# A change to a kernel

A Trainium2 kernel in Tile for eight cores. Each change is traced through the code before it is run; then its result is given, and at the end why.

## The inputs

From the reference program:

~~~python
kernel_name = 'mk_recurrent_d1_jaxref_r8_281d79'
~~~

The reference program's inputs, by name, type and shape, before any split over the cores:

~~~text
L0_attn_x: bfloat16 [16, 256, 128]
L0_attn_Wq: bfloat16 [128, 128]
L0_attn_Aq: bfloat16 [128, 8]
L0_attn_Bq: bfloat16 [8, 128]
L0_attn_Wk: bfloat16 [128, 128]
L0_attn_Ak: bfloat16 [128, 8]
L0_attn_Bk: bfloat16 [8, 128]
L0_attn_Wv: bfloat16 [128, 128]
L0_attn_Av: bfloat16 [128, 8]
L0_attn_Bv: bfloat16 [8, 128]
L0_attn_Wp: bfloat16 [128, 128]
L0_ffn_W1: bfloat16 [8, 128, 512]
L0_ffn_b1: bfloat16 [8, 512]
L0_ffn_W2: bfloat16 [8, 512, 128]
L0_ffn_b2: bfloat16 [8, 128]
L0_ffn_Wr: bfloat16 [128, 8]
L0_ffn_br: bfloat16 [8]
~~~

## The kernel

This version passes the check below.

~~~python
import numpy as np
import ml_dtypes
import concourse.bass as bass
import concourse.tile as tile
from concourse import mybir
from concourse.libnrt import PhysicalAddress, get_dma_mask_from_physical, logical_to_physical_core_id
BF = mybir.dt.bfloat16
F16 = mybir.dt.float16
F32 = mybir.dt.float32
ACTF = mybir.ActivationFunctionType
OP = mybir.AluOpType
AX = mybir.AxisListType
NEG = -1.0e30
MROW = 11
MSC = 64.0
def input_shard_spec():
    return {"L0_attn_x": (("core_a", "core_b", "hbm"), None, None)}
def _bc(ap, axis, n):
    shape = list(ap.shape)
    shape[axis] = n
    return ap.broadcast_to(shape)
def _consts():
    ident = np.eye(128)
    mask = np.where(np.arange(128)[None, :] > np.arange(128)[:, None], NEG, 0.0)
    jt = np.zeros((128, 256))
    for p in range(128):
        if p % 32 in (8, 9, 10):
            jt[p] = np.arange(256)
        if p % 32 == MROW:
            jt[p] = MSC
    start = 2.0 ** (-(2.0 ** (-(4 - 3))))
    slopes = [np.float32(start * start**i) for i in range(16)]
    al = np.zeros((128, 4), np.float32)
    for g in range(4):
        for r in range(4):
            s = np.float32(slopes[4 * g + r])
            for k in range(3):
                part = np.float32(s.astype(ml_dtypes.bfloat16))
                al[32 * r + 8 + k, g] = -part
                s = np.float32(s - part)
    rank = np.tile(8.0 - np.arange(8), (128, 1))
    return (
        np.concatenate([ident, al, rank], axis=1).astype(ml_dtypes.bfloat16),
        np.concatenate([jt, mask, mask.T], axis=1).astype(ml_dtypes.bfloat16),
    )
def kernel(tc, ins, outs):
    nc = tc.nc
    x_d = ins["L0_attn_x"]
    out = outs[0]
    ca_np, cb_np = _consts()
    ca_d = nc.inline_tensor(ca_np, name="ca")
    cb_d = nc.inline_tensor(cb_np, name="cb")
    with (
        tc.sbuf_pool(name="s", bufs=1) as s,
        tc.sbuf_pool(name="w", bufs=2) as w,
        tc.psum_pool(name="pa", bufs=2) as pa,
        tc.psum_pool(name="pf", bufs=2) as pf,
        tc.psum_pool(name="py", bufs=1) as py,
        tc.psum_pool(name="pm", bufs=1) as pm,
    ):
        x = s.tile([128, 2, 2, 128], BF, name="x")
        ca = s.tile([128, 140], BF, name="ca")
        cb = s.tile([128, 512], BF, name="cb")
        la = s.tile([128, 3, 32], BF, name="la")
        lb = s.tile([128, 128], BF, name="lb")
        wqkv = s.tile([128, 3, 128], BF, name="wqkv")
        wp = s.tile([128, 128], BF, name="wp")
        wr = s.tile([128, 8], BF, name="wr")
        br = s.tile([128, 8], BF, name="br")
        b1 = s.tile([8, 512], BF, name="b1")
        b2 = s.tile([8, 128], BF, name="b2")
        w1 = s.tile([128, 8, 512], BF, name="w1")
        w2 = s.tile([128, 8, 4, 128], BF, name="w2")
        nc.vector.memset(la[:], 0.0)
        nc.sync.dma_start(out=x[:], in_=x_d[:, :, :].rearrange("b (p c) d -> p b c d", c=2))
        nc.scalar.dma_start(out=ca[:], in_=ca_d[:, :])
        for i, n in enumerate("qkv"):
            (nc.sync, nc.sync, nc.scalar)[i].dma_start(out=la[:, i, 0:8], in_=ins["L0_attn_A" + n][:, :])
            nc.gpsimd.dma_start(out=lb[32 * i : 32 * i + 8, :], in_=ins["L0_attn_B" + n][:, :])
        for i, n in enumerate("qkv"):
            (nc.scalar, nc.sync, nc.sync)[i].dma_start(out=wqkv[:, i], in_=ins["L0_attn_W" + n][:, :])
        nc.sync.dma_start(out=wr[:], in_=ins["L0_ffn_Wr"][:, :])
        nc.sync.dma_start(out=cb[:], in_=cb_d[:, :])
        nc.gpsimd.dma_start(out=br[:], in_=_bc(ins["L0_ffn_br"][:].unsqueeze(0), 0, 128))
        nc.sync.dma_start(out=b1[:], in_=ins["L0_ffn_b1"][:, :])
        nc.sync.dma_start(out=wp[:], in_=ins["L0_attn_Wp"][:, :])
        for h in range(2):
            es = slice(4 * h, 4 * h + 4)
            nc.sync.dma_start(out=w1[:, es], in_=ins["L0_ffn_W1"][es].rearrange("e d h -> d e h"))
            nc.sync.dma_start(out=w2[:, es], in_=ins["L0_ffn_W2"][es].rearrange("e (p c) d -> p e c d", c=4))
        nc.sync.dma_start(out=b2[:], in_=ins["L0_ffn_b2"][:, :])
        ident = ca[:, 0:128]
        alb = ca[:, 128:132]
        rank = ca[:, 132:140]
        jt = cb[:, 0:256]
        mask2 = _bc(cb[:, 256:384].unsqueeze(1), 1, 2)
        maskT2 = _bc(cb[:, 384:512].unsqueeze(1), 1, 2)
        tiny = s.tile([128, 4], F32, name="tiny")
        mhalf = s.tile([128, 4], F32, name="mhalf")
        wz = s.tile([128, 512], BF, name="wz")
        every = [s.tile([128, 7, 256], BF, name=f"every{b}") for b in range(2)]
        nc.vector.memset(tiny[:], 1.0)
        nc.vector.memset(wz[:], 0.0)
        tiny3 = s.tile([128, 4], F32, name="tiny3")
        nc.scalar.activation(tiny3[:], tiny[:], ACTF.Exp)
        nc.gpsimd.memset(mhalf[:], -0.5)
        psel = s.tile([128, 16, 32], BF, name="psel")
        nc.vector.memset(psel[:], 0.0)
        nc.vector.memset(every[0][:], 0.0)
        nc.vector.memset(every[1][:, 3:7], 0.0)
        nc.gpsimd.memset(every[1][:, 0:3], 0.0)
        ones = s.tile([128, 128], BF, name="ones")
        nc.gpsimd.memset(ones[:], 1.0)
        nc.gpsimd.tensor_copy(psel[:, :, 0:8], ident.rearrange("p (h d) -> p h d", d=8))
        psel = psel[:].rearrange("p h d -> p (h d)")
        nm = [s.tile([128, 4, 32], BF, name=f"nm{i}") for i in range(2)]
        mT = [s.tile([128, 128], F16, name=f"mT{i}") for i in range(8)]
        for i in range(2):
            nc.gpsimd.memset(nm[i][:], 0.0)
        v1 = s.tile([128, 4, 16, 9], F16, name="v1")
        pz = py.tile([128, 512], F32, name="pz", tag="y")
        for _ in range(7):
            nc.tensor.matmul(pz[:], wz[:, 0:128], wz[:], start=True, stop=True)
        al = s.tile([128, 4], F32, name="al")
        st = s.tile([128, 4, 6], F32, name="st")
        mv = s.tile([128, 4, 2], F32, name="mv")
        ve = s.tile([128, 4], F32, name="ve")
        rstd = s.tile([128, 4], F32, name="rstd")
        nmr = s.tile([128, 1], F32, name="nmr")
        xn = s.tile([128, 4, 128], F16, name="xn")
        xc = x[:].rearrange("p b c d -> p (b c) d")
        aT = s.tile([96, 128], BF, name="aT")
        xT = s.tile([128, 4, 128], BF, name="xT")
        we = s.tile([128, 3, 128], F16, name="we")
        wqT = s.tile([128, 512], F16, name="wqT")
        wkT = s.tile([128, 512], F16, name="wkT")
        wvT = s.tile([128, 128], F16, name="wvT")
        xnT = s.tile([128, 2, 256], F16, name="xnT")
        xnT2 = xnT[:].rearrange("d b t -> d (b t)")
        wpT = s.tile([128, 128], BF, name="wpT")
        lg = s.tile([128, 5, 8], F32, name="lg")
        lgc = s.tile([128, 4, 8], F32, name="lgc")
        lmx = s.tile([128, 4], F32, name="lmx")
        eqm = s.tile([128, 4, 8], F32, name="eqm")
        idx = s.tile([128, 4], BF, name="idx")
        idxb = s.tile([128, 2, 256], BF, name="idxb")
        b1T = s.tile([128, 4, 8], F32, name="b1T")
        qT = [s.tile([128, 2, 256], F16, name=f"qT{g}") for g in range(4)]
        kT = [s.tile([128, 2, 256], F16, name=f"kT{g}") for g in range(4)]
        with tc.manual_schedule(
            engines={mybir.EngineType.PE, mybir.EngineType.DVE, mybir.EngineType.Activation, mybir.EngineType.Pool}
        ):
            for c in range(4):
                nc.vector.bn_stats(st[:, c], xc[:, c])
            for c in range(4):
                nc.vector.bn_aggr(mv[:, c], st[:, c])
            nc.vector.tensor_scalar(ve[:], mv[:, :, 1], 1e-5, None, OP.add)
            nc.gpsimd.tensor_tensor(rstd[:], ve[:], mhalf[:], OP.pow)
            nc.vector.tensor_copy(al[:], alb)
            paT = pf.tile([96, 128], BF, name="paT", tag="f")
            nc.tensor.transpose(paT[:], la[:].rearrange("p n r -> p (n r)"), ident)
            nc.scalar.activation(aT[:], paT[:], ACTF.Copy, scale=2.0)
            pt = pf.tile([128, 4, 128], BF, name="pt", tag="f")
            for c in range(4):
                nc.tensor.transpose(pt[:, c], xc[:, c], ident)
            nc.scalar.copy(xT[:], pt[:])
            pab = pa.tile([128, 2, 512], F32, name="pab", tag="a")
            pav = pm.tile([128, 128], F32, name="pav", tag="m")
            for i in range(3):
                dst = pab[:, i, 0:128] if i < 2 else pav[:]
                nc.tensor.matmul(dst, aT[32 * i : 32 * i + 8, :], lb[32 * i : 32 * i + 8, :], start=True, stop=True)
            nc.vector.tensor_tensor(we[:, 0:2], pab[:, :, 0:128], wqkv[:, 0:2], OP.add)
            pwq = pf.tile([128, 512], F32, name="pwq", tag="f")
            nc.tensor.matmul(pwq[:], we[:, 0], psel, start=True, stop=True)
            pwk = pf.tile([128, 512], F32, name="pwk", tag="f")
            nc.tensor.matmul(pwk[:], we[:, 1], psel, start=True, stop=True)
            prl = pa.tile([128, 2, 512], F32, name="prl", tag="a")
            rl = prl[:, 0, 0:40].rearrange("p (n e) -> p n e", e=8)
            for c in range(4):
                nc.tensor.matmul(rl[:, c], xT[:, c], wr[:], start=True, stop=True)
            nc.tensor.matmul(rl[:, 4], ones[:], wr[:], start=True, stop=True)
            nc.vector.scalar_tensor_tensor(nmr[:], mv[:, 3:4, 0], -1.0, rstd[:, 3:4], OP.mult, OP.mult)
            nc.scalar.activation(xn[:, 3], xc[:, 3], ACTF.Identity, bias=nmr[:], scale=rstd[:, 3:4])
            for c in range(3):
                nc.vector.tensor_scalar(xn[:, c], xc[:, c], mv[:, c, 0:1], rstd[:, c : c + 1], OP.subtract, OP.mult)
            nc.vector.tensor_tensor(we[:, 2], pav[:], wqkv[:, 2], OP.add)
            ptn0 = py.tile([128, 2, 128], F32, name="ptn0", tag="y")
            ptn1 = pm.tile([128, 2, 128], F32, name="ptn1", tag="m")
            for c in range(2):
                nc.tensor.matmul(ptn0[:, c], xn[:, c], ident, start=True, stop=True)
            nc.tensor.matmul(ptn1[:, 1], xn[:, 3], ident, start=True, stop=True)
            nc.tensor.matmul(ptn1[:, 0], xn[:, 2], ident, start=True, stop=True)
            nc.scalar.activation(wqT[:], pwq[:], ACTF.Copy, scale=1.0 / np.sqrt(8.0))
            nc.vector.tensor_copy(wkT[:], pwk[:])
            nc.scalar.copy(xnT[:, 0].rearrange("d (p c) -> d p c", c=2), ptn0[:].rearrange("d c p -> d p c"))
            nc.vector.tensor_copy(xnT[:, 1].rearrange("d (p c) -> d p c", c=2), ptn1[:].rearrange("d c p -> d p c"))
            nc.scalar.copy(lg[:], rl)
            nc.gpsimd.tensor_tensor(lgc[:], _bc(mv[:, :, 0:1], 2, 8), _bc(lg[:, 4:5], 1, 4), OP.mult)
            nc.gpsimd.tensor_tensor(lgc[:], lg[:, 0:4], lgc[:], OP.subtract)
            nc.gpsimd.tensor_tensor(lgc[:], lgc[:], _bc(rstd[:].unsqueeze(2), 2, 8), OP.mult)
            nc.gpsimd.tensor_tensor(lgc[:], lgc[:], _bc(br[:].unsqueeze(1), 1, 4), OP.add)
            nc.gpsimd.memset(v1[:], 1.0)
            def qk(g):
                pool, tag = ((pf, "f"), (pf, "f")) if g % 2 == 0 else ((py, "y"), (pm, "m")), None
                (p0, t0), (p1, t1) = pool
                pq = p0.tile([128, 512], F32, name="pq", tag=t0)
                pk = p1.tile([128, 512], F32, name="pk", tag=t1)
                nc.tensor.matmul(pq[:], wqT[:, g * 128 : g * 128 + 128], xnT2, start=True, stop=True)
                nc.tensor.matmul(pk[:], wkT[:, g * 128 : g * 128 + 128], xnT2, start=True, stop=True)
                nc.scalar.activation(
                    qT[g][:].rearrange("p b t -> p (b t)"), pq[:], ACTF.Identity, bias=al[:, g : g + 1]
                )
                nc.vector.tensor_tensor(
                    kT[g][:], pk[:].rearrange("p (b t) -> p b t", b=2), _bc(jt.unsqueeze(1), 1, 2), OP.add
                )
            qk(0)
            nc.vector.tensor_reduce(lmx[:], lgc[:], axis=AX.X, op=OP.max)
            nc.vector.tensor_tensor(eqm[:], lgc[:], _bc(lmx[:].unsqueeze(2), 2, 8), OP.is_equal)
            nc.gpsimd.tensor_tensor(eqm[:], eqm[:], _bc(rank.unsqueeze(1), 1, 4), OP.mult)
            qk(1)
            nc.vector.tensor_reduce(idx[:], eqm[:], axis=AX.X, op=OP.max)
            pwv = pa.tile([128, 2, 512], F32, name="pwv", tag="a")
            nc.tensor.matmul(pwv[:, 0, 0:128], we[:, 2], ident, start=True, stop=True)
            b1v = b1[:].rearrange("e (p c) -> e p c", c=4)
            for c in range(4):
                nc.tensor.matmul(pwv[:, 1, 8 * c : 8 * c + 8], b1v[:, :, c], ident[0:8, 0:8], start=True, stop=True)
            pwp = pwv[:, 1, 64:128].bitcast(BF)
            nc.tensor.transpose(pwp, wp[:], ident)
            nc.scalar.activation(wpT[:], pwp, ACTF.Copy, scale=0.5)
            nc.scalar.copy(wvT[:], pwv[:, 0, 0:128])
            nc.scalar.copy(b1T[:].rearrange("p c e -> p (c e)"), pwv[:, 1, 0:32])
            pidx = pf.tile([128, 2, 2, 128], F32, name="pidx", tag="f")
            for c in range(4):
                nc.tensor.matmul(
                    pidx[:, c // 2, c % 2], _bc(idx[:, c : c + 1], 1, 128), ident, start=True, stop=True
                )
            nc.scalar.copy(
                idxb[:].rearrange("d b (p c) -> d b c p", c=2), pidx[:]
            )
        xm = s.tile([128, 8, 512], BF, name="xm")
        idxb2 = idxb[:].rearrange("d b t -> d (b t)")
        def ffn_mask(e):
            mk = w.tile([128, 512], BF, name="mk", bufs=4)
            nc.vector.tensor_scalar(mk[:], idxb2, float(8 - e), None, OP.is_equal)
            nc.gpsimd.tensor_tensor(xm[:, e], mk[:], xnT2, OP.mult)
        def vproj():
            ps = pm.tile([128, 4, 128], F32, name="pv", tag="m")
            for c in range(4):
                nc.tensor.matmul(ps[:, c], xnT2[:, c * 128 : c * 128 + 128], wvT[:], start=True, stop=True)
            nc.scalar.copy(v1[:, :, :, 0:8], ps[:].rearrange("p c (h d) -> p c h d", d=8))
        yacc = {}
        hq = []
        def ffn_up(n):
            e, c = divmod(n, 4)
            w1v = w1[:, e].rearrange("d (p c) -> d p c", c=4)
            ps = pf.tile([128, 512], F32, name="ph", tag="f")
            nc.tensor.matmul(ps[:], w1v[:, :, c], xm[:, e], start=True, stop=True)
            h = w.tile([128, 512], BF, name="h", bufs=4)
            if n % 2 == 0:
                nc.scalar.activation(h[:], ps[:], ACTF.Relu, bias=b1T[:, c, e : e + 1])
            else:
                nc.vector.tensor_scalar(h[:], ps[:], b1T[:, c, e : e + 1], 0.0, OP.add, OP.max)
            hq.append((e, c, h))
        def ffn_down():
            e, c, h = hq.pop(0)
            if "y" not in yacc:
                yacc["y"] = py.tile([128, 512], F32, name="yT", tag="y")
            yT = yacc["y"]
            nc.tensor.matmul(yT[:], w2[:, e, c], h[:], start=(e == 0 and c == 0), stop=False)
            if e == 7 and c == 3:
                ob = _bc(ones[0:8, 0:1], 1, 512)
                nc.tensor.matmul(yT[:], b2[:], ob, start=False, stop=True)
        mx = [s.tile([128, 4, 4, 3], F32, name=f"mx{b}") for b in range(2)]
        def rows(n):
            b, g, rr = n // 8, (n // 2) % 4, n % 2
            return b, g, rr
        def s1(n):
            b, g, rr = rows(n)
            S = pa.tile([128, 2, 512], F32, name="S", tag="a")
            for k in range(2):
                r = 2 * rr + k
                q = qT[g][32 * r : 32 * r + MROW, b]
                kk = kT[g][32 * r : 32 * r + MROW, b]
                nc.tensor.matmul(S[:, k, 0:128], q[:, 0:128], kk[:, 0:128], start=True, stop=False, skip_group_check=True)
                nc.tensor.matmul(S[:, k, 128:384], q[:, 128:256], kk[:, 0:256], start=False, stop=False, skip_group_check=True)
            return S
        def diag(S, m):
            for k in range(2):
                dg = S[:, k].rearrange("p (n c) -> p n c", c=128)[:, 0:4:2]
                nc.tensor.matmul(dg, ident, m, start=False, stop=True, skip_group_check=True)
        def rowmax(n, S):
            b, g, rr = rows(n)
            diag(S, mask2)
            nc.vector.tensor_reduce(
                mx[b][:, g, 2 * rr : 2 * rr + 2, :],
                S[:, :, 0:384].rearrange("p k (n c) -> p k n c", c=128),
                axis=AX.X,
                op=OP.max,
            )
        def fold(b, g):
            i = 4 * b + g
            t = nm[i % 2]
            nc.vector.tensor_copy(t[:, :, 0], mx[b][:, g, :, 0])
            nc.vector.tensor_tensor(t[:, :, 1], mx[b][:, g, :, 1], mx[b][:, g, :, 2], OP.max)
        def fold_b(b, g):
            i = 4 * b + g
            t = nm[i % 2]
            if "m" not in yacc:
                yacc["m"] = pm.tile([128, 512], F32, name="mall", tag="m")
            ps = yacc["m"][:, 384:448].bitcast(BF)
            nc.tensor.transpose(ps, t[:].rearrange("p r i -> p (r i)"), ident)
            nc.scalar.activation(mT[i][:], ps, ACTF.Copy, scale=-1.0 / MSC)
            for q in range(2):
                nc.sync.dma_start(
                    out=qT[g][MROW : MROW + 97 : 32, b, 128 * q : 128 * q + 128], in_=mT[i][q : q + 97 : 32, :]
                )
        o = s.tile([128, 2, 2, 128], BF, name="o")
        oT = s.tile([128, 2, 256], BF, name="oT")
        pend = {}
        po = {}
        def s2(n):
            b, g, rr = rows(n)
            S = pa.tile([128, 2, 512], F32, name="S", tag="a")
            for k in range(2):
                r = 2 * rr + k
                q = qT[g][32 * r : 32 * r + MROW + 1, b]
                kk = kT[g][32 * r : 32 * r + MROW + 1, b]
                nc.tensor.matmul(S[:, k, 0:256], kk[:, 0:128], q[:, 0:256], start=True, stop=False, skip_group_check=True)
                nc.tensor.matmul(S[:, k, 256:384], kk[:, 128:256], q[:, 128:256], start=False, stop=False, skip_group_check=True)
            return S
        def probs(n, S):
            diag(S, maskT2)
            P = w.tile([128, 2, 384], F16, name="P", bufs=3)
            nc.scalar.activation(P[:], S[:, :, 0:384], ACTF.Exp)
            pend[n] = P
        def pv(n):
            b, g, rr = rows(n)
            P = pend.pop(n)
            if n % 8 == 0:
                po[b] = yacc["m"][:, 0:288].rearrange("p (q h d) -> p q h d", q=2, h=16)
            p = po[b]
            for k in range(2):
                hh = 4 * g + 2 * rr + k
                nc.tensor.matmul(p[:, 0, hh], P[:, k, 0:128], v1[:, 2 * b, hh], start=True, stop=True, skip_group_check=True)
                nc.tensor.matmul(p[:, 1, hh], P[:, k, 128:256], v1[:, 2 * b, hh], start=True, stop=False, skip_group_check=True)
                nc.tensor.matmul(p[:, 1, hh], P[:, k, 256:384], v1[:, 2 * b + 1, hh], start=False, stop=True, skip_group_check=True)
        def norm(b):
            p = po[b]
            rc = w.tile([128, 2, 16], F32, name="rc")
            nc.vector.reciprocal(rc[:], p[:, :, :, 8])
            nc.vector.tensor_tensor(
                o[:, b].rearrange("p q (h d) -> p q h d", d=8), p[:, :, :, 0:8], _bc(rc[:].unsqueeze(3), 3, 8), OP.mult
            )
        def norm_b(b):
            pt = pf.tile([128, 2, 128], BF, name="poT", tag="f")
            for qb in range(2):
                nc.tensor.transpose(pt[:, qb], o[:, b, qb], ident)
            nc.vector.tensor_copy(oT[:, b], pt[:].rearrange("d q t -> d (q t)"))
        th = s.tile([128, 512], F32, name="th")
        gT = s.tile([128, 2, 256], BF, name="gT")
        gt = s.tile([128, 2, 2, 128], BF, name="gt")
        def gate():
            yT = yacc["y"]
            nc.scalar.activation(th[:], yT[:], ACTF.Tanh, scale=0.5)
            nc.vector.scalar_tensor_tensor(gT[:].rearrange("d b t -> d (b t)"), th[:], 1.0, yT[:], OP.add, OP.mult)
        def gate_b():
            pt = pf.tile([128, 2, 2, 128], BF, name="pgt", tag="f")
            for b in range(2):
                gv = gT[:, b].rearrange("d (p c) -> d p c", c=2)
                for c in range(2):
                    nc.tensor.transpose(pt[:, b, c], gv[:, :, c], ident)
            nc.vector.tensor_copy(gt[:], pt[:])
        res = s.tile([128, 2, 2, 128], BF, name="res")
        def final(b):
            ps = pf.tile([128, 2, 128], F32, name="pao", tag="f")
            ov = oT[:, b].rearrange("d (p c) -> d p c", c=2)
            for c in range(2):
                nc.tensor.matmul(ps[:, c], ov[:, :, c], wpT[:], start=True, stop=True)
            t = w.tile([128, 2, 128], F32, name="t")
            nc.vector.tensor_tensor(t[:], ps[:], gt[:, b], OP.mult)
            nc.vector.tensor_tensor(res[:, b], t[:], x[:, b], OP.add)
        def send(cc, b):
            for arm in tc.SwitchCoreId([mybir.EngineType.Pool], n=256):
                base = arm.logical - arm.logical % 8
                rank_ = arm.logical % 8
                phys0 = logical_to_physical_core_id(base, arm.node_id_4) % 128
                if rank_ == 0:
                    inc = 0
                    for r in range(1, 8):
                        ph = logical_to_physical_core_id(base + r, arm.node_id_4) % 128
                        inc += bin(get_dma_mask_from_physical(ph, phys0)).count("1")
                    if b == 0:
                        cc.wait_entry_barrier(synchronizes=[e[:] for e in every])
                    cc.wait_inc(cc.sems[b], inc, acquire=[every[b][:]])
                else:
                    me = int(arm) % 128
                    pa0 = PhysicalAddress.from_phys(phys0)
                    cc.remote_dma(
                        every[b][:, rank_ - 1],
                        res[:, b].rearrange("p c d -> p (c d)"),
                        remote_sem=cc.sems[b],
                        pid=pa0.pnc,
                        routing_id=pa0.rid,
                        dma_engine_mask=get_dma_mask_from_physical(me, phys0),
                    )
        SK = 5
        N = 16
        st_ = {"f": 0}
        def up(k):
            for _ in range(k):
                if st_["f"] < 32:
                    ffn_up(st_["f"])
                    st_["f"] += 1
        def down(keep):
            while len(hq) > keep:
                ffn_down()
        with tc.collective(replica_groups=[list(range(8))], shared_outs=[e[:] for e in every], sems=2) as cc:
            with tc.manual_schedule(engines={mybir.EngineType.PE, mybir.EngineType.DVE, mybir.EngineType.Activation, mybir.EngineType.Pool}):
                for i in range(N + SK + 1):
                    j = i - SK
                    Sa = s1(i) if i < N else None
                    Sb = s2(j) if 0 <= j < N else None
                    if i <= N and i >= 2 and i % 2 == 0:
                        fold_b((i - 2) // 8, ((i - 2) // 2) % 4)
                    if Sa is not None:
                        rowmax(i, Sa)
                        if i % 2 == 1:
                            fold(i // 8, (i // 2) % 4)
                    if Sb is not None:
                        probs(j, Sb)
                    if i < 4:
                        ffn_mask(2 * i)
                        ffn_mask(2 * i + 1)
                    if i == 0:
                        vproj()
                    if i < 2:
                        qk(i + 2)
                    if i >= 2:
                        up(1)
                        down(2)
                        up(1)
                    if j - 1 >= 0:
                        pv(j - 1)
                        if j - 1 == 7:
                            norm(0)
                        if j - 1 == 8:
                            norm_b(0)
                    down(2)
                    if 2 <= i < SK + 2:
                        up(1)
                        down(2)
                    if st_["f"] == 32:
                        down(0)
                    if i == 16:
                        gate()
                    if i == 17:
                        gate_b()
                        final(0)
                norm(1)
                norm_b(1)
                final(1)
            for b in range(2):
                send(cc, b)
        orow = out[:, :, :].rearrange("b (p c) d -> p b (c d)", c=2)
        nc.sync.dma_start(out=orow[:, 0:1], in_=res[:, 0:1].rearrange("p b c d -> p b (c d)"))
        nc.sync.dma_start(out=orow[:, 2:16:2], in_=every[0][:])
        nc.scalar.dma_start(out=orow[:, 1:2], in_=res[:, 1:2].rearrange("p b c d -> p b (c d)"))
        nc.scalar.dma_start(out=orow[:, 3:9:2], in_=every[1][:, 0:3])
        nc.sync.dma_start(out=orow[:, 9:16:2], in_=every[1][:, 3:7])
~~~

## The check

Each version is built for the chip and then run in the instruction-level simulator with its race detector on. The run must end, and the outputs must be finite and agree with the reference within bounds. A version can fail by a data race, a semaphore race, a deadlock, NaN or inf, wrong values, a read of memory that it has not written, or a refusal by the build. The simulator fills memory that was never written with NaN and refuses most reads of bytes that still belong to an earlier tile. Tile gives a tile its slot at its first write; tiles of one tag take their slots in the order in which the code first writes them, while other ready work may be reordered; a deadlock over slots is found when the kernel is built.

## Change 1, to the kernel above

~~~diff
--- before.py
+++ after.py
@@ -113,8 +113,7 @@
         nc.gpsimd.memset(ones[:], 1.0)
         nc.gpsimd.tensor_copy(psel[:, :, 0:8], ident.rearrange("p (h d) -> p h d", d=8))
         psel = psel[:].rearrange("p h d -> p (h d)")
-        nm = [s.tile([128, 4, 32], BF, name=f"nm{i}") for i in range(2)]
-        mT = [s.tile([128, 128], F16, name=f"mT{i}") for i in range(8)]
+        nm = [s.tile([128, 2, 128], BF, name=f"nm{i}") for i in range(2)]
         for i in range(2):
             nc.gpsimd.memset(nm[i][:], 0.0)
         v1 = s.tile([128, 4, 16, 9], F16, name="v1")
@@ -244,7 +243,7 @@
             nc.vector.tensor_scalar(mk[:], idxb2, float(8 - e), None, OP.is_equal)
             nc.gpsimd.tensor_tensor(xm[:, e], mk[:], xnT2, OP.mult)
         def vproj():
-            ps = pm.tile([128, 4, 128], F32, name="pv", tag="m")
+            ps = pf.tile([128, 4, 128], F32, name="pv", tag="f")
             for c in range(4):
                 nc.tensor.matmul(ps[:, c], xnT2[:, c * 128 : c * 128 + 128], wvT[:], start=True, stop=True)
             nc.scalar.copy(v1[:, :, :, 0:8], ps[:].rearrange("p c (h d) -> p c h d", d=8))
@@ -297,23 +296,23 @@
                 axis=AX.X,
                 op=OP.max,
             )
-        def fold(b, g):
-            i = 4 * b + g
-            t = nm[i % 2]
-            nc.vector.tensor_copy(t[:, :, 0], mx[b][:, g, :, 0])
-            nc.vector.tensor_tensor(t[:, :, 1], mx[b][:, g, :, 1], mx[b][:, g, :, 2], OP.max)
-        def fold_b(b, g):
-            i = 4 * b + g
-            t = nm[i % 2]
+        def fold(n):
+            b, g, rr = rows(n)
+            m = mx[b][:, g, 2 * rr : 2 * rr + 2]
+            t = nm[n % 2]
+            nc.vector.tensor_copy(t[:, 0, 0:2], m[:, :, 0])
+            nc.vector.tensor_tensor(t[:, 1, 0:2], m[:, :, 1], m[:, :, 2], OP.max)
+        def fold_b(n):
+            b, g, rr = rows(n)
             if "m" not in yacc:
                 yacc["m"] = pm.tile([128, 512], F32, name="mall", tag="m")
-            ps = yacc["m"][:, 384:448].bitcast(BF)
-            nc.tensor.transpose(ps, t[:].rearrange("p r i -> p (r i)"), ident)
-            nc.scalar.activation(mT[i][:], ps, ACTF.Copy, scale=-1.0 / MSC)
+            ps = yacc["m"][:, 384:512].bitcast(BF)
             for q in range(2):
-                nc.sync.dma_start(
-                    out=qT[g][MROW : MROW + 97 : 32, b, 128 * q : 128 * q + 128], in_=mT[i][q : q + 97 : 32, :]
-                )
+                nc.tensor.transpose(ps[:, 128 * q : 128 * q + 128], nm[n % 2][:, q], ident)
+            mt = w.tile([2, 256], F16, name="mT", bufs=4)
+            nc.scalar.activation(mt[:], ps[0:2], ACTF.Copy, scale=-1.0 / MSC)
+            p0 = 64 * rr + MROW
+            nc.sync.dma_start(out=qT[g][p0 : p0 + 33 : 32, b], in_=mt[:])
         o = s.tile([128, 2, 2, 128], BF, name="o")
         oT = s.tile([128, 2, 256], BF, name="oT")
         pend = {}
@@ -376,7 +375,7 @@
             ov = oT[:, b].rearrange("d (p c) -> d p c", c=2)
             for c in range(2):
                 nc.tensor.matmul(ps[:, c], ov[:, :, c], wpT[:], start=True, stop=True)
-            t = w.tile([128, 2, 128], F32, name="t")
+            t = w.tile([128, 2, 128], BF, name="t")
             nc.vector.tensor_tensor(t[:], ps[:], gt[:, b], OP.mult)
             nc.vector.tensor_tensor(res[:, b], t[:], x[:, b], OP.add)
         def send(cc, b):
@@ -403,7 +402,7 @@
                         routing_id=pa0.rid,
                         dma_engine_mask=get_dma_mask_from_physical(me, phys0),
                     )
-        SK = 5
+        SK = 3
         N = 16
         st_ = {"f": 0}
         def up(k):
@@ -420,21 +419,21 @@
                     j = i - SK
                     Sa = s1(i) if i < N else None
                     Sb = s2(j) if 0 <= j < N else None
-                    if i <= N and i >= 2 and i % 2 == 0:
-                        fold_b((i - 2) // 8, ((i - 2) // 2) % 4)
+                    if 1 <= i <= N:
+                        fold_b(i - 1)
                     if Sa is not None:
                         rowmax(i, Sa)
-                        if i % 2 == 1:
-                            fold(i // 8, (i // 2) % 4)
+                        fold(i)
                     if Sb is not None:
                         probs(j, Sb)
+                    if i == 0:
+                        qk(2)
+                        qk(3)
+                    if i == 1:
+                        vproj()
                     if i < 4:
                         ffn_mask(2 * i)
                         ffn_mask(2 * i + 1)
-                    if i == 0:
-                        vproj()
-                    if i < 2:
-                        qk(i + 2)
                     if i >= 2:
                         up(1)
                         down(2)
@@ -446,7 +445,7 @@
                         if j - 1 == 8:
                             norm_b(0)
                     down(2)
-                    if 2 <= i < SK + 2:
+                    if 2 <= i < 7:
                         up(1)
                         down(2)
                     if st_["f"] == 32:
@@ -455,6 +454,7 @@
                         gate()
                     if i == 17:
                         gate_b()
+                    if i == 18:
                         final(0)
                 norm(1)
                 norm_b(1)
~~~

### Trace

1. Hunks in order.
 - `nm` becomes two tiles `[128, 2, 128]` BF and the eight `mT` tiles go.
 - `vproj` moves its PSUM tile from tag "m" (one slot) to tag "f" (two slots).
 - `fold` and `fold_b` now work per step n instead of per (b, g). They use `mall` columns 384:512, two transposes, a `[2, 256]` tile `mT` with `bufs=4`, and one DMA into two rows of `qT[g]`.
 - `t` in `final` becomes BF.
 - `SK` goes from 5 to 3.
 - The loop calls `fold_b(i - 1)` and `fold(i)` each trip, runs `qk(2)` and `qk(3)` at i=0 and `vproj` at i=1, fixes the extra `up` range at 7, and moves `final(0)` to i=18.

2. Does `nm` carry the right numbers? `t[:, 0, 0:2]` takes `m[:, :, 0]`, shape [128, 2], for query block 0, one column per k. `t[:, 1, 0:2]` takes the max of columns 1 and 2, for query block 1. Columns 2..127 keep the zeros of `nc.gpsimd.memset(nm[i][:], 0.0)`, and nothing else writes them. The transposes therefore read only written bytes.

3. Shapes in `fold_b`. `yacc["m"][:, 384:512].bitcast(BF)` is 128 fp32 words, so 256 BF columns, starting at byte 1536 and ending at the bank's 2048. `po` uses 0:288, so the two are disjoint. Each transpose takes [128, 128] to `ps[:, 128*q : 128*q+128]`. The Trainium skill's PSUM page says that a 2-byte transpose writes pairs as aligned words, and that a unit-step run of even length lands correctly; 128 columns from an aligned start satisfy that. Row k, column 128q+p then holds the maximum of head k for query 128q+p. `ps[0:2]` is [2, 256], and `mt` has the same shape. A BF read of PSUM by ScalarE is allowed, and the write goes to SBUF.

4. Does the DMA hit the right rows? `p0 = 64 * rr + MROW`, so n=0 gives partitions 11 and 43, and n=1 gives 75 and 107. `s2` reads `32 * r : 32 * r + MROW + 1` with r = 2rr+k, whose last row is 64rr+32k+11. These agree. For n=15: b=1, g=3, rr=1, rows 75 and 107 of `qT[3]`, b=1. The destination `qT[g][p0 : p0 + 33 : 32, b]` is [2, 256], stepping partitions in dim 0 only.

5. Is that row present before `s2` reads it? `fold_b(n)` runs at trip n+1 and `s2(n)` at trip n+3, later in program order, so Tile records the read after the DMA's write. The shorter `SK` only lengthens the wait. First trips: `fold(0)` at i=0, `fold_b(0)` at i=1, `s2(0)` at i=3. Middle: n=7 is at 7, 8 and 10. Last: `fold_b(15)` at i=16 (allowed by `1 <= i <= N`) and `s2(15)` at i=18. The first write of row 11, by the `qk` activation, is 0 (`psel` and `al` are zero there), and for g=2 and 3 it comes at i=0, before `fold_b(4)` at i=5.

6. Buffer reuse. `nm[n % 2]` is rewritten by `fold(n+2)` at trip n+2, after the transposes of trip n+1 in the code; Tile orders that write after the read. `mt` has four slots, and the fifth activation waits for the first DMA, issued at trip 1, which depends on nothing from trip 5. No cycle arises.

7. Can tag "m" deadlock? Its tiles in order of first write are `pav`, `ptn1`, `pk` of `qk(1)`, `pk` of `qk(3)` at i=0, then `mall` at i=1 from `fold_b(0)`. The `pk` of `qk(3)` is read by the DVE add in `kT[3]`, queued at i=0 after `fold(0)` and before anything of i=1. `mall` is live until `norm(1)`, so a later "m" tile first written while it is live would hang; the old `vproj` at i=1 would have been such a tile, but it now says `tag="f"`. No further "m" tile follows.

8. Tag "y": `pq` of `qk(3)` at i=0, then `yT` from the first `ffn_down` at i=2. That order holds.

9. Tag "f": `pidx`, then `pq` and `pk` of `qk(2)` at i=0, `pv` at i=1, then `ph` from i=2. Each is emptied by an ACT or DVE instruction placed directly after it in the code. `qk(2)`'s second tile needs `pidx` freed by the `idxb` copy, earlier on ACT. `pv` needs a `qk(2)` read on ACT or DVE, also earlier. All four waits point backwards.

10. Tag "a": per trip `s1(i)` then `s2(j)`, two slots. PE then meets `fold_b(i-1)`'s transposes, which wait for `fold(i-1)` on DVE, and that waits only on trip i-1's reduce. The diagonal matmuls follow. Nothing earlier needs something later.

11. Does the `mall` bank suffer from the new transposes? The same page warns that a 2-byte transpose clears the bank's written bits. The only accumulation there is `p[:, 1, hh]`, whose `start=True, stop=False` matmul is followed at once by its `start=False` partner. Manual schedule keeps PE in code order, and `fold_b` is never between them, so the bits survive. ScalarE's read of `ps[0:2]` and VectorE's `norm` share the bank with PE writes, but it is all one tile, and Tile orders same-bank accesses of different engines.

12. Loop counts with SK=3: i runs 0..19, so `pv(j - 1)` covers n = 0 at i=4 to n = 15 at i=19. `norm(0)` comes at i=11 and `pv(8)` at i=12. FFN ups: three per trip for i=2..6 make 15, then two per trip reach 31 at i=14 and 32 at i=15, where `down(0)` closes `yT`. `gate()` at i=16 reads a finished sum. `xm[7]` is made at i=3, before its first use with n=28. `hq` holds at most three, under `bufs=4`.

13. `final(0)` at i=18 follows `gate_b` at 17 and `norm_b(0)` at 12. `v1` is filled at i=1 and first read at i=4.

14. Numbers. The row maximum is subtracted through `jt`'s constant 64 in row 11 and cancels in the softmax; its BF and F16 roundings match the old ones. `t` in BF adds one rounding of about 2^-9 of the product, next to `res`, which is BF already. No reduction runs in BF there. SBUF growth is small: `nm` adds 512 bytes, `t` saves 1024, and `mT` is level.

15. Weighing: no fault was found. The riskiest new access is the first write of `mall` at i=1 in the single "m" slot, closed by `vproj` using `tag="f"` and `qk(3)` sitting at i=0. Next is the single-step DMA into row 11, closed by `p0 = 64 * rr + MROW` and the two-trip gap. The BF `t` is a slight risk to the bounds. The forecast is a pass.

Verdict before the run: it passes the check (chance of passing: 90 in 100).

### Result

The version passed the check.

## Why change 1 passed

A near version deadlocked:

~~~text
concourse.bass_interp.DeadlockException: Deadlock detected!
Tile pk_359 (needed by I-361, InstMatmult from kernel.py::208) is waiting for a slot of tag 'm' of pool 'pm' (bufs=1); all of that tag's slots are held by mall_348.
If the tiles on a line above must be live at the same time, raise bufs= for their tag or give some of them another tag.
Core 0, ins I-363, InstTensorTensor from kernel.py::212 deadlocked waiting for instruction I-361, InstMatmult from kernel.py::208 to complete in instruction I-363
Core 0, ins I-365, InstTensorScalarPtr from kernel.py::243 deadlocked waiting for instruction I-363, InstTensorTensor from kernel.py::212 to start in instruction I-365
[cut]
~~~

From that version to this one (the hunks that bear on the fault; 3 others are left out):

~~~diff
--- before.py
+++ after.py
@@ -244,5 +244,5 @@
             nc.gpsimd.tensor_tensor(xm[:, e], mk[:], xnT2, OP.mult)
         def vproj():
-            ps = pm.tile([128, 4, 128], F32, name="pv", tag="m")
+            ps = pf.tile([128, 4, 128], F32, name="pv", tag="f")
             for c in range(4):
                 nc.tensor.matmul(ps[:, c], xnT2[:, c * 128 : c * 128 + 128], wvT[:], start=True, stop=True)
@@ -429,7 +427,8 @@
                     if Sb is not None:
                         probs(j, Sb)
-                    if i < 2:
-                        qk(i + 2)
                     if i == 0:
+                        qk(2)
+                        qk(3)
+                    if i == 1:
                         vproj()
                     if i < 4:
~~~

The rule is in the check and the message: tag "m" of `pm` has one slot, and tiles of a tag are first written in code order. `mall` first takes that slot in `fold_b(0)`, now at i=1 instead of i=2, and `pv` and `norm` use it to the end. Any "m" tile first written later, while `mall` is live, can get no slot.

The near version kept `if i < 2: qk(i + 2)`, so `qk(3)` ran at i=1, behind `fold_b(0)`. Its `pk` uses tag "m". The message names this: `pk_359`, needed by matmul I-361, waits for the slot held by `mall_348`. The `kT` add I-363 waits for I-361, and the `ffn_mask` instruction I-365 waits behind it. That stop came at build, so nothing reached a chip.

Here `qk(2)` and `qk(3)` both run at i=0, before `mall`. `vproj` is now at i=1, after `fold_b(0)`, so its old tag "m" would meet the same block (not run); `tag="f"` avoids it. In the passing kernel `fold_b` began at i=2, after `vproj` at i=0 and `qk(3)` at i=1.

The trace in hindsight. Step 7 decided it: it lists the "m" tiles with `qk(3)` ahead of `mall` and names the `vproj` hazard, which is the near version's kind of failure.

Step 10 is false in one clause: `fold(i-1)` "waits only on trip i-1's reduce". It also rewrites `nm[(i-1) % 2]`, so it waits for the transposes of `fold_b(i-3)` at trip i-2, as step 6 implies. That wait points backwards, so the conclusion stands.

The pass settles step 15's doubt about the BF `t` for these inputs, and the slot order for the build. No step rested on left-out lines.

To carry over. When a change makes a long-lived tile's first write earlier in a one-slot tag, list every tile of that tag in code order and check that none is first written after it while it is live.
